# A change to a kernel

A Trainium2 kernel in Tile. Each change is traced through the code before it is run; then its result is given, and at the end why.

## The inputs

The reference program's inputs, by name, type and shape:

~~~text
L0_attn_x: float32 [4, 1024, 1024]
L0_attn_Wq: float32 [1024, 1024]
L0_attn_Wv: float32 [1024, 1024]
L0_attn_Wg: float32 [1024, 1024]
L0_attn_Wo: float32 [1024, 1024]
L0_attn_beta: float32 [16]
L0_attn_ln_g: float32 [1024]
L0_attn_ln_b: float32 [1024]
L0_ffn_router_w: float32 [64, 1024]
L0_ffn_w1: float32 [64, 384, 1024]
L0_ffn_v1: float32 [64, 384, 1024]
L0_ffn_w2: float32 [64, 384, 1024]
~~~

## The kernel

This version passes the check below.

~~~python
from contextlib import ExitStack
import concourse.bass as bass
import concourse.tile as tile
from concourse import mybir
from concourse._compat import with_exitstack
from concourse.masks import make_identity
F32 = mybir.dt.float32
I32 = mybir.dt.int32
AF = mybir.ActivationFunctionType
ALU = mybir.AluOpType
AX = mybir.AxisListType
PSUM = bass.MemoryType.PSUM
DRAM = bass.MemoryType.DRAM
P = 128
B, S, D = 4, 1024, 1024
NTOK = B * S
KD = D // P
KH = KD // 2
SH = S // 2
NM = SH // P
E, K, F, C = 64, 8, 384, 128
KF = F // P
ROW = D + E
NROW = NTOK + C
EPS = 1e-5
EXP_MIN = -87.3
TAKEN = -1.0e30
NSLOT = 7
BLOCKS = ((0, 0), (1, 0), (1, 1), (0, 1))
def left_sums(eng, t):
    eng.tensor_tensor(t[:, 4], t[:, 3], t[:, 2], ALU.add)
    eng.tensor_tensor(t[:, 5], t[:, 4], t[:, 0], ALU.subtract)
    eng.tensor_tensor(t[:, 3], t[:, 0], t[:, 3], ALU.subtract)
    eng.tensor_tensor(t[:, 6], t[:, 1], t[:, 5], ALU.subtract)
def right_sums(eng, blocks, new):
    t3 = blocks["T3"] = new("T3")
    eng.tensor_tensor(t3, blocks["B22"], blocks["B12"], ALU.subtract)
    t1 = blocks["T1"] = blocks.pop("B12")
    eng.tensor_tensor(t1, t1, blocks["B11"], ALU.subtract)
    t2 = blocks["T2"] = new("T2")
    eng.tensor_tensor(t2, blocks["B22"], t1, ALU.subtract)
    t4 = blocks["T4"] = new("T4")
    eng.tensor_tensor(t4, blocks["B21"], t2, ALU.subtract)
def product(nc, psum, pool, lhs, blocks, c11, c12, c22, name):
    def acc(ps, slot, right, start, stop):
        for k in range(KH):
            nc.tensor.matmul(
                ps,
                lhsT=lhs[:, slot, k, :],
                rhs=blocks[right][:, k, :],
                start=start and k == 0,
                stop=stop and k == KH - 1,
                skip_group_check=True,
            )
    def copied(ps, part):
        t = pool.tile([P, SH], F32, tag="sc", name=f"sc{part}_{name}")
        nc.scalar.copy(t, ps)
        return t
    a = psum.tile([P, SH], F32, tag="a", name=f"pa_{name}")
    acc(a, 0, "B11", True, True)
    s1 = copied(a, 1)
    b = psum.tile([P, SH], F32, tag="b", name=f"pb_{name}")
    acc(b, 1, "B21", True, True)
    nc.vector.tensor_tensor(c11, b, s1, ALU.add)
    c = psum.tile([P, SH], F32, tag="c", name=f"pc_{name}")
    acc(c, 4, "T1", True, True)
    s5 = copied(c, 5)
    acc(a, 5, "T2", False, True)
    s2 = copied(a, 2)
    acc(c, 6, "B22", False, True)
    nc.vector.tensor_tensor(c12, c, s2, ALU.add)
    acc(a, 3, "T3", False, True)
    nc.vector.tensor_tensor(c22, a, s5, ALU.add)
    acc(a, 2, "T4", False, True)
    return a
@with_exitstack
def kernel_body(
    ctx: ExitStack,
    tc: tile.TileContext,
    x: bass.AP,
    wq: bass.AP,
    wv: bass.AP,
    wg: bass.AP,
    wo: bass.AP,
    beta: bass.AP,
    ln_g: bass.AP,
    ln_b: bass.AP,
    router: bass.AP,
    w1: bass.AP,
    v1: bass.AP,
    w2: bass.AP,
    out: bass.AP,
):
    nc = tc.nc
    const = ctx.enter_context(tc.tile_pool(name="const", bufs=1))
    dram = ctx.enter_context(tc.tile_pool(name="dram", bufs=1, space=DRAM))
    rows = dram.tile([NROW, ROW], F32, name="rows")
    gated = dram.tile([B, NM, P, 4, KH, P], F32, name="gated")
    wsum = dram.tile([3, NM, P, NSLOT, KH, P], F32, name="wsum")
    ident = const.tile([P, P], F32, name="ident")
    make_identity(nc, ident)
    idx = const.tile([P, E], I32, name="idx")
    attn_and_routing(
        tc, const, ident, rows, gated, wsum, idx, x, (wv, wq, wg), beta, ln_g, ln_b, router, out
    )
    experts_and_output(tc, ident, rows, gated, idx, wo, w1, v1, w2, out)
@with_exitstack
def attn_and_routing(
    ctx, tc, const, ident, rows, gated, wsum, idx, x, wvqg, beta, ln_g, ln_b, router, out
):
    nc = tc.nc
    xpool = ctx.enter_context(tc.tile_pool(name="x", bufs=4))
    quarter = ctx.enter_context(tc.tile_pool(name="quarter", bufs=8))
    wpool = ctx.enter_context(tc.tile_pool(name="attn_w", bufs=2))
    one = ctx.enter_context(tc.tile_pool(name="one", bufs=1))
    line = ctx.enter_context(tc.tile_pool(name="line", bufs=5))
    scratch = ctx.enter_context(tc.tile_pool(name="scratch", bufs=4))
    small = ctx.enter_context(tc.tile_pool(name="small", bufs=2))
    ps_p = ctx.enter_context(tc.tile_pool(name="ps_p", bufs=2, space=PSUM))
    ps_t = ctx.enter_context(tc.tile_pool(name="ps_t", bufs=1, space=PSUM))
    ps_r = ctx.enter_context(tc.tile_pool(name="ps_r", bufs=1, space=PSUM))
    lam = one.tile([P, KD], F32, name="lam")
    nc.scalar.dma_start(out=lam, in_=beta)
    nc.scalar.activation(lam, lam, AF.Sigmoid)
    g_sb = one.tile([P, KD], F32, name="g_sb")
    nc.scalar.dma_start(out=g_sb, in_=ln_g)
    b_sb = one.tile([P, KD], F32, name="b_sb")
    nc.scalar.dma_start(out=b_sb, in_=ln_b)
    r_sb = one.tile([P, KD, E], F32, name="r_sb")
    nc.scalar.dma_start(out=r_sb, in_=router)
    eps = one.tile([P, 1], F32, name="eps")
    nc.gpsimd.memset(eps, EPS)
    mean_w = one.tile([P, P], F32, name="mean_w")
    nc.gpsimd.memset(mean_w, 1.0 / D)
    zero = line.tile([P, D], F32, tag="line", name="zero")
    nc.vector.memset(zero, 0.0)
    nc.gpsimd.dma_start(out=rows[NTOK:NROW, 0:D], in_=zero)
    nc.gpsimd.dma_start(out=rows[NTOK:NROW, D:ROW], in_=zero[:, 0:E])
    nc.gpsimd.dma_start(out=out[NTOK:NROW, :], in_=zero)
    key_i = line.tile([E, S], I32, tag="line", name="key_i")
    nc.gpsimd.iota(key_i, pattern=[[-B, S]], base=0, channel_multiplier=0)
    key0 = one.tile([E, S], F32, name="key0")
    nc.vector.tensor_copy(key0, key_i)
    best = one.tile([E, C], F32, name="best")
    nc.vector.memset(best, 0.0)
    quarters = {}
    sels = {}
    def prep(b, h):
        blocks = quarters.setdefault(b, {})
        xs = []
        mv = small.tile([P, NM, 2], F32, tag="mv", name=f"mv_{b}_{h}")
        for j in range(NM):
            t = xpool.tile([P, D], F32, tag="x", name=f"x_{b}_{h}_{j}")
            r0 = b * S + h * SH + j * P
            nc.sync.dma_start(out=t, in_=x[r0 : r0 + P, :])
            st = small.tile([P, 2, 6], F32, tag="st", name=f"st_{b}_{h}_{j}")
            for i in range(2):
                nc.vector.bn_stats(st[:, i, :], t[:, i * 512 : (i + 1) * 512])
            nc.vector.bn_aggr(mv[:, j, :], st)
            xs.append(t)
        rs = small.tile([P, NM], F32, tag="rs", name=f"rs_{b}_{h}")
        nc.scalar.activation(rs, mv[:, :, 1], AF.Sqrt, bias=eps)
        nc.vector.reciprocal(rs, rs)
        for i in range(2):
            blocks[f"B{i + 1}{h + 1}"] = quarter.tile(
                [P, KH, SH], F32, tag="quarter", name=f"xT_{b}_{h}_{i}"
            )
        for j, t in enumerate(xs):
            nc.vector.tensor_scalar(
                t, t, mv[:, j, 0:1], rs[:, j : j + 1], ALU.subtract, ALU.mult
            )
            r0 = b * S + h * SH + j * P
            nc.gpsimd.dma_start(out=rows[r0 : r0 + P, 0:D], in_=t)
            for i in range(2):
                pt = ps_t.tile([P, KH, P], F32, tag="t", name=f"pt_{b}_{h}_{j}_{i}")
                for k in range(KH):
                    c = i * KH + k
                    nc.tensor.transpose(pt[:, k, :], t[:, c * P : (c + 1) * P], ident)
                nc.scalar.copy(blocks[f"B{i + 1}{h + 1}"][:, :, j * P : (j + 1) * P], pt)
    def route(b, h):
        blocks = quarters[b]
        lg = ps_r.tile([P, NM, E], F32, tag="r", name=f"lg_{b}_{h}")
        for i in range(2):
            for j in range(NM):
                for k in range(KH):
                    nc.tensor.matmul(
                        lg[:, j, :],
                        lhsT=blocks[f"B{i + 1}{h + 1}"][:, k, j * P : (j + 1) * P],
                        rhs=r_sb[:, i * KH + k, :],
                        start=(i == 0 and j == 0 and k == 0),
                        stop=(i == 1 and j == NM - 1 and k == KH - 1),
                        skip_group_check=True,
                    )
        wide = [P, NM, E]
        mx = small.tile([P, NM], F32, tag="mx", name=f"mx_{b}_{h}")
        nc.vector.tensor_reduce(mx, lg, AX.X, ALU.max)
        sh = small.tile(wide, F32, tag="sh", name=f"sh_{b}_{h}")
        nc.vector.tensor_tensor(sh, lg, mx.unsqueeze(2).to_broadcast(wide), ALU.subtract)
        nc.vector.tensor_scalar(sh, sh, EXP_MIN, None, ALU.max)
        sel = small.tile(wide, F32, tag="sel", name=f"sel_{b}_{h}")
        for j in range(NM):
            top = small.tile([P, K], F32, tag="top", name=f"top_{b}_{h}_{j}")
            nc.vector.max(top, sh[:, j, :])
            nc.vector.match_replace(sel[:, j, :], top, sh[:, j, :], TAKEN)
        nc.vector.tensor_tensor(sel, sel, sh, ALU.is_lt)
        nc.scalar.activation(sh, sh, AF.Exp)
        nc.vector.tensor_tensor(sh, sh, sel, ALU.mult)
        sm = small.tile([P, NM], F32, tag="sm", name=f"sm_{b}_{h}")
        nc.vector.tensor_reduce(sm, sh, AX.X, ALU.add)
        nc.vector.reciprocal(sm, sm)
        nc.vector.tensor_tensor(sh, sh, sm.unsqueeze(2).to_broadcast(wide), ALU.mult)
        r0 = b * S + h * SH
        nc.gpsimd.dma_start(
            out=rows[r0 : r0 + SH, D:ROW].rearrange("(j p) e -> p j e", p=P), in_=sh
        )
        sels[b, h] = sel
    def take(b):
        cur = one.tile([E, C + S], F32, tag="cur", name=f"cur_{b}")
        for h in range(2):
            sT = ps_r.tile([E, SH], F32, tag="r", name=f"sT_{b}_{h}")
            for j in range(NM):
                nc.tensor.transpose(
                    sT[:, j * P : (j + 1) * P], sels[b, h][:, j, :], ident
                )
            cols = slice(h * SH, (h + 1) * SH)
            nc.vector.scalar_tensor_tensor(
                cur[:, C + h * SH : C + (h + 1) * SH],
                key0[:, cols],
                float(NTOK - b),
                sT,
                ALU.add,
                ALU.mult,
            )
        nc.vector.tensor_copy(cur[:, 0:C], best)
        for r in range(C // 8):
            eight = best[:, r * 8 : r * 8 + 8]
            nc.vector.max(eight, cur)
            if r < C // 8 - 1:
                nc.vector.match_replace(cur, eight, cur, 0.0)
    def sums(b):
        right_sums(
            nc.vector,
            quarters[b],
            lambda n: quarter.tile([P, KH, SH], F32, tag="quarter", name=f"x{n}_{b}"),
        )
    def load_block(to, w, i, c0, n):
        nc.sync.dma_start(
            out=to,
            in_=w[i * SH : (i + 1) * SH, c0 : c0 + n].rearrange("(k p) n -> p k n", p=P),
        )
    def weights(b, w, m):
        t = wpool.tile([P, NSLOT, KH, P], F32, tag="w", name=f"w_{b}_{w}_{m}")
        if b == 0:
            for slot, (i, o) in enumerate(BLOCKS):
                load_block(t[:, slot], wvqg[w], i, o * SH + m * P, P)
            left_sums(nc.gpsimd, t)
            nc.sync.dma_start(out=wsum[w, m], in_=t)
        else:
            nc.sync.dma_start(out=t, in_=wsum[w, m])
        return t
    H0, H1 = slice(0, SH), slice(SH, S)
    def states(b, m):
        lo = line.tile([P, S], F32, tag="line", name=f"lo_{b}_{m}")
        hi = line.tile([P, S], F32, tag="line", name=f"hi_{b}_{m}")
        c21 = product(
            nc, ps_p, scratch, weights(b, 0, m), quarters[b],
            lo[:, H0], lo[:, H1], hi[:, H1], f"v_{b}_{m}",
        )
        def scan(to, of, c, initial):
            decay = lam[:, c : c + 1].to_broadcast([P, to.shape[-1]])
            nc.vector.tensor_tensor_scan(to, decay, of, initial, ALU.mult, ALU.add)
        scan(lo, lo, m, 0.0)
        scan(hi[:, H0], c21, m + KH, 0.0)
        scan(hi[:, H1], hi[:, H1], m + KH, hi[:, SH - 1 : SH])
        return lo, hi
    for h in range(2):
        prep(0, h)
        route(0, h)
    sums(0)
    for b in range(B):
        nc.sync.dma_start(out=out[b * S : (b + 1) * S, :], in_=x[b * S : (b + 1) * S, :])
        y = one.tile([P, KD, S], F32, tag="y", name=f"y_{b}")
        shift = one.tile([P, S], F32, tag="shift", name=f"shift_{b}")
        sum1 = one.tile([P, S], F32, tag="sum1", name=f"sum1_{b}")
        sum2 = one.tile([P, S], F32, tag="sum2", name=f"sum2_{b}")
        def all_channels(t, h, name):
            ps = ps_r.tile([P, SH], F32, tag="r", name=name)
            nc.tensor.matmul(
                ps, lhsT=mean_w, rhs=t[:, h * SH : (h + 1) * SH], start=True, stop=True
            )
            return ps
        for m in range(NM):
            lo, hi = states(b, m)
            c21 = product(
                nc, ps_p, scratch, weights(b, 1, m), quarters[b],
                y[:, m, H0], y[:, m, H1], y[:, m + KH, H1], f"q_{b}_{m}",
            )
            nc.vector.tensor_tensor(y[:, m + KH, H0], c21, hi[:, H0], ALU.mult)
            nc.vector.tensor_tensor(y[:, m, :], y[:, m, :], lo, ALU.mult)
            nc.vector.tensor_tensor(y[:, m + KH, H1], y[:, m + KH, H1], hi[:, H1], ALU.mult)
            if m == 0:
                nc.gpsimd.tensor_tensor(sum1, y[:, 0, :], y[:, KH, :], ALU.add)
                for h, cols in enumerate((H0, H1)):
                    ps = all_channels(sum1, h, f"sh_{b}_{h}")
                    nc.scalar.activation(shift[:, cols], ps, AF.Copy, scale=float(NM))
            for i, c in enumerate((m, m + KH)):
                nc.vector.tensor_tensor(y[:, c, :], y[:, c, :], shift, ALU.subtract)
                sq = line.tile([P, S], F32, tag="line", name=f"sq_{b}_{c}")
                if m == 0 and i == 0:
                    nc.scalar.activation(sum2, y[:, c, :], AF.Square)
                    continue
                nc.scalar.activation(sq, y[:, c, :], AF.Square)
                nc.gpsimd.tensor_tensor(sum2, sum2, sq, ALU.add)
                nc.gpsimd.tensor_tensor(
                    sum1, y[:, 0, :] if m == 0 else sum1, y[:, c, :], ALU.add
                )
            if m == 0 and b + 1 < B:
                prep(b + 1, 0)
                route(b + 1, 0)
        mean = one.tile([P, S], F32, tag="shift", name=f"mean_{b}")
        rstd = one.tile([P, S], F32, tag="rstd", name=f"rstd_{b}")
        for h, cols in enumerate((H0, H1)):
            ps = all_channels(sum1, h, f"mean_{b}_{h}")
            nc.scalar.copy(mean[:, cols], ps)
        nc.scalar.activation(rstd, mean, AF.Square)
        for h, cols in enumerate((H0, H1)):
            ps = all_channels(sum2, h, f"var_{b}_{h}")
            nc.vector.tensor_tensor(rstd[:, cols], ps, rstd[:, cols], ALU.subtract)
        nc.scalar.activation(rstd, rstd, AF.Sqrt, bias=eps)
        nc.vector.reciprocal(rstd, rstd)
        for m in range(NM):
            if m == NM - 1 and b + 1 < B:
                prep(b + 1, 1)
                route(b + 1, 1)
                sums(b + 1)
            lo = line.tile([P, S], F32, tag="line", name=f"glo_{b}_{m}")
            hi = line.tile([P, S], F32, tag="line", name=f"ghi_{b}_{m}")
            c21 = product(
                nc, ps_p, scratch, weights(b, 2, m), quarters[b],
                lo[:, H0], lo[:, H1], hi[:, H1], f"g_{b}_{m}",
            )
            nc.scalar.activation(hi[:, H0], c21, AF.Silu)
            nc.scalar.activation(lo, lo, AF.Silu)
            nc.scalar.activation(hi[:, H1], hi[:, H1], AF.Silu)
            for i, (c, gate) in enumerate(((m, lo), (m + KH, hi))):
                yc = y[:, c, :]
                nc.vector.tensor_tensor(yc, yc, mean, ALU.subtract)
                nc.vector.scalar_tensor_tensor(
                    yc, yc, g_sb[:, c : c + 1], rstd, ALU.mult, ALU.mult
                )
                nc.vector.scalar_tensor_tensor(
                    yc, yc, b_sb[:, c : c + 1], gate, ALU.add, ALU.mult
                )
                for h in range(2):
                    slot = (0, 1)[i] if h == 0 else (3, 2)[i]
                    nc.gpsimd.dma_start(
                        out=gated[b, :, :, slot, m, :].rearrange("u p j -> p u j"),
                        in_=yc[:, h * SH : (h + 1) * SH].rearrange("p (u j) -> p u j", u=NM),
                    )
        take(b)
    kT = ps_r.tile([P, E], F32, tag="r", name="kT")
    nc.tensor.transpose(kT, best, ident[0:E, 0:E])
    spare_i = small.tile([P, 1], I32, tag="spare_i", name="spare_i")
    nc.gpsimd.iota(spare_i, pattern=[[0, 1]], base=NTOK - NTOK // B, channel_multiplier=1)
    spare = small.tile([P, 1], F32, tag="spare", name="spare")
    nc.vector.tensor_copy(spare, spare_i)
    t_i = small.tile([P, E], I32, tag="t_i", name="t_i")
    nc.vector.tensor_scalar(t_i, kT, -1.0, float(NTOK), ALU.mult, ALU.add)
    b_i = small.tile([P, E], I32, tag="b_i", name="b_i")
    nc.vector.tensor_scalar(b_i, t_i, B - 1, 10, ALU.bitwise_and, ALU.logical_shift_left)
    s_i = small.tile([P, E], I32, tag="s_i", name="s_i")
    nc.vector.tensor_scalar(s_i, t_i, 2, None, ALU.logical_shift_right)
    r_f = small.tile([P, E], F32, tag="r_f", name="r_f")
    nc.vector.tensor_tensor(r_f, b_i, s_i, ALU.add)
    empty = small.tile([P, E], F32, tag="empty", name="empty")
    nc.vector.tensor_scalar(empty, kT, 0.0, spare, ALU.is_equal, ALU.mult)
    nc.vector.tensor_tensor(idx, r_f, empty, ALU.add)
@with_exitstack
def experts_and_output(ctx, tc, ident, rows, gated, idx, wo, w1, v1, w2, out):
    nc = tc.nc
    wpool = ctx.enter_context(tc.tile_pool(name="exp_w", bufs=6))
    opool = ctx.enter_context(tc.tile_pool(name="out_w", bufs=1))
    ypool = ctx.enter_context(tc.tile_pool(name="gated", bufs=2))
    xpool = ctx.enter_context(tc.tile_pool(name="xg", bufs=2))
    work = ctx.enter_context(tc.tile_pool(name="work", bufs=2))
    scratch = ctx.enter_context(tc.tile_pool(name="o_scratch", bufs=4))
    ps_p = ctx.enter_context(tc.tile_pool(name="ps_o", bufs=1, space=PSUM))
    ps_t = ctx.enter_context(tc.tile_pool(name="ps_et", bufs=1, space=PSUM))
    ps_h = ctx.enter_context(tc.tile_pool(name="ps_eh", bufs=1, space=PSUM))
    ps_y = ctx.enter_context(tc.tile_pool(name="ps_ey", bufs=2, space=PSUM))
    def load(e):
        ts = []
        for n, w in (("w1", w1), ("v1", v1), ("w2", w2)):
            t = wpool.tile([P, KD * F], F32, tag="w", name=f"{n}_{e}")
            nc.sync.dma_start(out=t, in_=w[e])
            ts.append(t)
        return [
            t.rearrange("p (k f) -> p k f", k=k) for t, k in zip(ts, (KD, KD, KF))
        ]
    def gather(e):
        xg = xpool.tile([P, ROW], F32, tag="xg", name=f"xg_{e}")
        nc.gpsimd.indirect_dma_start(
            out=xg,
            out_offset=None,
            in_=rows,
            in_offset=bass.IndirectOffsetOnAxis(ap=idx[:, e : e + 1], axis=0),
        )
        wt = work.tile([P, 1], F32, tag="wt", name=f"wt_{e}")
        nc.gpsimd.tensor_copy(wt, xg[:, D + e : D + e + 1])
        return xg, wt
    def turned(e, xg):
        xT = work.tile([P, KD, P], F32, tag="xgT", name=f"xgT_{e}")
        for h in range(2):
            pt = ps_t.tile([P, 4, P], F32, tag="t", name=f"ept_{e}_{h}")
            for q in range(4):
                k = h * 4 + q
                nc.tensor.transpose(pt[:, q, :], xg[:, k * P : (k + 1) * P], ident)
            nc.scalar.copy(xT[:, h * 4 : h * 4 + 4, :], pt)
        return xT
    def hidden(e, xT, t1, tv):
        ph = []
        for n, w in enumerate((t1, tv)):
            ps = ps_h.tile([P, F], F32, tag=f"h{n}", name=f"h{n}_{e}")
            for k in range(KD):
                nc.tensor.matmul(
                    ps, lhsT=xT[:, k, :], rhs=w[:, k, :], start=(k == 0), stop=(k == KD - 1)
                )
            ph.append(ps)
        act = work.tile([P, F], F32, tag="act", name=f"act_{e}")
        nc.scalar.activation(act, ph[0], AF.Silu)
        nc.vector.tensor_tensor(act, act, ph[1], ALU.mult)
        return act
    def output(e, wt, act, t2):
        hT = work.tile([P, KF, P], F32, tag="hT", name=f"hT_{e}")
        pt = ps_t.tile([P, KF, P], F32, tag="t", name=f"hpt_{e}")
        for j in range(KF):
            nc.tensor.transpose(pt[:, j, :], act[:, j * P : (j + 1) * P], ident)
        nc.vector.tensor_copy(hT, pt)
        ys = xpool.tile([P, D], F32, tag="ys", name=f"ys_{e}")
        for h in range(2):
            cols = slice(h * 512, (h + 1) * 512)
            ps = ps_y.tile([P, 512], F32, tag="y", name=f"y_{e}_{h}")
            for j in range(KF):
                nc.tensor.matmul(
                    ps, lhsT=hT[:, j, :], rhs=t2[:, j, cols], start=(j == 0), stop=(j == KF - 1)
                )
            nc.vector.tensor_scalar(ys[:, cols], ps, wt, None, ALU.mult)
        nc.gpsimd.indirect_dma_start(
            out=out,
            out_offset=bass.IndirectOffsetOnAxis(ap=idx[:, e : e + 1], axis=0),
            in_=ys,
            in_offset=None,
            compute_op=ALU.add,
        )
    wo_b = {}
    def wo_block(name):
        return opool.tile([P, KH, SH], F32, tag=f"wo_{name}", name=f"wo_{name}")
    def load_block(to, w, i, c0, n):
        nc.sync.dma_start(
            out=to,
            in_=w[i * SH : (i + 1) * SH, c0 : c0 + n].rearrange("(k p) n -> p k n", p=P),
        )
    def load_wo():
        for name, (i, o) in zip(("B11", "B21", "B22", "B12"), BLOCKS):
            wo_b[name] = wo_block(name)
            load_block(wo_b[name], wo, i, o * SH, SH)
        right_sums(nc.vector, wo_b, wo_block)
    def load_gated(u):
        t = ypool.tile([P, NSLOT, KH, P], F32, tag="gated", name=f"gated_{u}")
        nc.sync.dma_start(out=t[:, 0:4], in_=gated[u // NM, u % NM])
        return t
    def project(u, t):
        b, m = u // NM, u % NM
        left_sums(nc.vector, t)
        lo = xpool.tile([P, D], F32, tag="o", name=f"olo_{u}")
        hi = xpool.tile([P, D], F32, tag="o", name=f"ohi_{u}")
        c21 = product(
            nc, ps_p, scratch, t, wo_b, lo[:, 0:SH], lo[:, SH:D], hi[:, SH:D], f"o_{u}"
        )
        nc.scalar.copy(hi[:, 0:SH], c21)
        for h, o in enumerate((lo, hi)):
            r0 = b * S + h * SH + m * P
            nc.gpsimd.dma_start(out=out[r0 : r0 + P, :], in_=o, accum_op=ALU.add)
    loaded, gathered = {}, {}
    def fetch(e):
        if e < E:
            loaded[e], gathered[e] = load(e), gather(e)
    units = B * NM
    per = E // units
    fetch(0)
    load_wo()
    y_next = load_gated(0)
    fetch(1)
    turn = turned(0, gathered[0][0])
    before = None
    for e in range(E):
        act = hidden(e, turn, loaded[e][0], loaded[e][1])
        fetch(e + 2)
        if e + 1 < E:
            turn = turned(e + 1, gathered[e + 1][0])
        if before is not None:
            output(*before)
        before = (e, gathered.pop(e)[1], act, loaded.pop(e)[2])
        if e % per == per - 1:
            u = e // per
            t, y_next = y_next, load_gated(u + 1) if u + 1 < units else None
            project(u, t)
    output(*before)
def kernel(**inputs):
    import numpy as np
    import concourse.bacc as bacc
    from concourse.bass_utils import run_bass_kernel_spmd
    a = {name: np.asarray(v) for name, v in inputs.items()}
    def channels(v):
        return v.reshape(KD, P).T
    def up(w):
        return w.reshape(E, F, KD, P).transpose(0, 3, 2, 1).reshape(E, P, KD * F)
    beta = a["L0_attn_beta"]
    given = {
        "x": a["L0_attn_x"].reshape(NTOK, D),
        "wq": a["L0_attn_Wq"],
        "wv": a["L0_attn_Wv"],
        "wg": a["L0_attn_Wg"],
        "wo": a["L0_attn_Wo"],
        "beta": channels(np.repeat(beta, D // beta.shape[0])),
        "ln_g": channels(a["L0_attn_ln_g"]),
        "ln_b": channels(a["L0_attn_ln_b"]),
        "router": a["L0_ffn_router_w"].reshape(E, KD, P).transpose(2, 1, 0),
        "w1": up(a["L0_ffn_w1"]),
        "v1": up(a["L0_ffn_v1"]),
        "w2": a["L0_ffn_w2"].reshape(E, KF, P, D).transpose(0, 2, 1, 3).reshape(E, P, KF * D),
    }
    nc = bacc.Bacc("TRN2", target_bir_lowering=False, num_devices=1)
    arrays, args = {}, []
    for name, v in given.items():
        v = np.ascontiguousarray(v)
        arrays[f"in_{name}_dram"] = v
        args.append(
            nc.dram_tensor(
                f"in_{name}_dram", v.shape, mybir.dt.from_np(v.dtype), kind="ExternalInput"
            ).ap()
        )
    args.append(nc.dram_tensor("out_0_dram", (NROW, D), F32, kind="ExternalOutput").ap())
    with tile.TileContext(nc) as tc:
        kernel_body(tc, *args)
    r = run_bass_kernel_spmd(nc, [arrays], core_ids=[0])
    return r.results[0]["out_0_dram"][0:NTOK].reshape(B, S, D)
~~~

## The check

Each version is built for the chip and then run in the instruction-level simulator with its race detector on. The run must end, and the outputs must be finite and agree with the reference within bounds. A version can fail by a data race, a semaphore race, a deadlock, NaN or inf, wrong values, a read of memory that it has not written, or a refusal by the build. The simulator fills memory that was never written with NaN and refuses most reads of bytes that still belong to an earlier tile. Tile gives a tile its slot at its first write; tiles of one tag take their slots in the order in which the code first writes them, while other ready work may be reordered; a deadlock over slots is found when the kernel is built. The race detector takes semaphore waits and drains, with what follows from them, as order. Queue order serves between TensorE's matmuls and transposes, except in the row-tile case below; on another engine it does not order a compute instruction's write after an earlier compute instruction's read, whatever the distance. It also counts as data races, when nothing orders them, two engines on one PSUM bank and 32-partition quadrant, reads included; two matmuls from different row tiles of one tiling mode into one bank and quadrant; and two Pool instructions in which different Q7 cores both read or both write the same 16 partitions, the cores being counted from each operand's start partition. A wait on an engine's compute instruction covers its earlier compute instructions. Most reads of SBUF or PSUM bytes last written under another tensor's name are refused, padding included.

## Change 1, to the kernel above

~~~diff
--- before.py
+++ after.py
@@ -41,7 +41,7 @@
     eng.tensor_tensor(t2, blocks["B22"], t1, ALU.subtract)
     t4 = blocks["T4"] = new("T4")
     eng.tensor_tensor(t4, blocks["B21"], t2, ALU.subtract)
-def product(nc, psum, pool, lhs, blocks, c11, c12, c22, name):
+def product(nc, psum, pool, lhs, blocks, c11, c12, c22, then, before, name):
     def acc(ps, slot, right, start, stop):
         for k in range(KH):
             nc.tensor.matmul(
@@ -61,6 +61,8 @@
     s1 = copied(a, 1)
     b = psum.tile([P, SH], F32, tag="b", name=f"pb_{name}")
     acc(b, 1, "B21", True, True)
+    if before is not None:
+        before()
     nc.vector.tensor_tensor(c11, b, s1, ALU.add)
     c = psum.tile([P, SH], F32, tag="c", name=f"pc_{name}")
     acc(c, 4, "T1", True, True)
@@ -71,8 +73,10 @@
     nc.vector.tensor_tensor(c12, c, s2, ALU.add)
     acc(a, 3, "T3", False, True)
     nc.vector.tensor_tensor(c22, a, s5, ALU.add)
-    acc(a, 2, "T4", False, True)
-    return a
+    def rest():
+        acc(a, 2, "T4", False, True)
+        then(a)
+    return rest
 @with_exitstack
 def kernel_body(
     ctx: ExitStack,
@@ -109,11 +113,11 @@
     ctx, tc, const, ident, rows, gated, wsum, idx, x, wvqg, beta, ln_g, ln_b, router, out
 ):
     nc = tc.nc
-    xpool = ctx.enter_context(tc.tile_pool(name="x", bufs=4))
-    quarter = ctx.enter_context(tc.tile_pool(name="quarter", bufs=8))
+    xpool = ctx.enter_context(tc.tile_pool(name="x", bufs=2))
+    quarter = ctx.enter_context(tc.tile_pool(name="quarter", bufs=9))
     wpool = ctx.enter_context(tc.tile_pool(name="attn_w", bufs=2))
     one = ctx.enter_context(tc.tile_pool(name="one", bufs=1))
-    line = ctx.enter_context(tc.tile_pool(name="line", bufs=5))
+    line = ctx.enter_context(tc.tile_pool(name="line", bufs=7))
     scratch = ctx.enter_context(tc.tile_pool(name="scratch", bufs=4))
     small = ctx.enter_context(tc.tile_pool(name="small", bufs=2))
     ps_p = ctx.enter_context(tc.tile_pool(name="ps_p", bufs=2, space=PSUM))
@@ -194,7 +198,7 @@
         wide = [P, NM, E]
         mx = small.tile([P, NM], F32, tag="mx", name=f"mx_{b}_{h}")
         nc.vector.tensor_reduce(mx, lg, AX.X, ALU.max)
-        sh = small.tile(wide, F32, tag="sh", name=f"sh_{b}_{h}")
+        sh = one.tile(wide, F32, tag="sh", name=f"sh_{b}_{h}")
         nc.vector.tensor_tensor(sh, lg, mx.unsqueeze(2).to_broadcast(wide), ALU.subtract)
         nc.vector.tensor_scalar(sh, sh, EXP_MIN, None, ALU.max)
         sel = small.tile(wide, F32, tag="sel", name=f"sel_{b}_{h}")
@@ -259,24 +263,14 @@
             nc.sync.dma_start(out=t, in_=wsum[w, m])
         return t
     H0, H1 = slice(0, SH), slice(SH, S)
-    def states(b, m):
-        lo = line.tile([P, S], F32, tag="line", name=f"lo_{b}_{m}")
-        hi = line.tile([P, S], F32, tag="line", name=f"hi_{b}_{m}")
-        c21 = product(
-            nc, ps_p, scratch, weights(b, 0, m), quarters[b],
-            lo[:, H0], lo[:, H1], hi[:, H1], f"v_{b}_{m}",
-        )
-        def scan(to, of, c, initial):
-            decay = lam[:, c : c + 1].to_broadcast([P, to.shape[-1]])
-            nc.vector.tensor_tensor_scan(to, decay, of, initial, ALU.mult, ALU.add)
-        scan(lo, lo, m, 0.0)
-        scan(hi[:, H0], c21, m + KH, 0.0)
-        scan(hi[:, H1], hi[:, H1], m + KH, hi[:, SH - 1 : SH])
-        return lo, hi
+    def scan(to, of, c, initial):
+        decay = lam[:, c : c + 1].to_broadcast([P, to.shape[-1]])
+        nc.vector.tensor_tensor_scan(to, decay, of, initial, ALU.mult, ALU.add)
     for h in range(2):
         prep(0, h)
         route(0, h)
     sums(0)
+    left = None
     for b in range(B):
         nc.sync.dma_start(out=out[b * S : (b + 1) * S, :], in_=x[b * S : (b + 1) * S, :])
         y = one.tile([P, KD, S], F32, tag="y", name=f"y_{b}")
@@ -289,34 +283,77 @@
                 ps, lhsT=mean_w, rhs=t[:, h * SH : (h + 1) * SH], start=True, stop=True
             )
             return ps
+        def states(m, left):
+            lo = line.tile([P, S], F32, tag="line", name=f"lo_{b}_{m}")
+            hi = line.tile([P, S], F32, tag="line", name=f"hi_{b}_{m}")
+            def then(c21):
+                scan(lo, lo, m, 0.0)
+                scan(hi[:, H0], c21, m + KH, 0.0)
+                scan(hi[:, H1], hi[:, H1], m + KH, hi[:, SH - 1 : SH])
+            left = product(
+                nc, ps_p, scratch, weights(b, 0, m), quarters[b],
+                lo[:, H0], lo[:, H1], hi[:, H1], then, left, f"v_{b}_{m}",
+            )
+            return lo, hi, left
+        def queries(m, lo, hi, left):
+            def then(c21):
+                nc.vector.tensor_tensor(y[:, m + KH, H0], c21, hi[:, H0], ALU.mult)
+                nc.vector.tensor_tensor(y[:, m, :], y[:, m, :], lo, ALU.mult)
+                nc.vector.tensor_tensor(y[:, m + KH, H1], y[:, m + KH, H1], hi[:, H1], ALU.mult)
+                if m == 0:
+                    nc.gpsimd.tensor_tensor(sum1, y[:, 0, :], y[:, KH, :], ALU.add)
+                    for h, cols in enumerate((H0, H1)):
+                        ps = all_channels(sum1, h, f"sh_{b}_{h}")
+                        nc.scalar.activation(shift[:, cols], ps, AF.Copy, scale=float(NM))
+                for i, c in enumerate((m, m + KH)):
+                    nc.vector.tensor_tensor(y[:, c, :], y[:, c, :], shift, ALU.subtract)
+                    if m == 0 and i == 0:
+                        nc.scalar.activation(sum2, y[:, c, :], AF.Square)
+                        continue
+                    sq = line.tile([P, S], F32, tag="line", name=f"sq_{b}_{c}")
+                    nc.scalar.activation(sq, y[:, c, :], AF.Square)
+                    nc.gpsimd.tensor_tensor(sum2, sum2, sq, ALU.add)
+                    nc.gpsimd.tensor_tensor(
+                        sum1, y[:, 0, :] if m == 0 else sum1, y[:, c, :], ALU.add
+                    )
+            return product(
+                nc, ps_p, scratch, weights(b, 1, m), quarters[b],
+                y[:, m, H0], y[:, m, H1], y[:, m + KH, H1], then, left, f"q_{b}_{m}",
+            )
+        def gates(m, left):
+            lo = line.tile([P, S], F32, tag="line", name=f"glo_{b}_{m}")
+            hi = line.tile([P, S], F32, tag="line", name=f"ghi_{b}_{m}")
+            def then(c21):
+                nc.scalar.activation(hi[:, H0], c21, AF.Silu)
+                nc.scalar.activation(lo, lo, AF.Silu)
+                nc.scalar.activation(hi[:, H1], hi[:, H1], AF.Silu)
+                for i, (c, gate) in enumerate(((m, lo), (m + KH, hi))):
+                    yc = y[:, c, :]
+                    nc.vector.tensor_tensor(yc, yc, mean, ALU.subtract)
+                    nc.vector.scalar_tensor_tensor(
+                        yc, yc, g_sb[:, c : c + 1], rstd, ALU.mult, ALU.mult
+                    )
+                    nc.vector.scalar_tensor_tensor(
+                        yc, yc, b_sb[:, c : c + 1], gate, ALU.add, ALU.mult
+                    )
+                    for h in range(2):
+                        slot = (0, 1)[i] if h == 0 else (3, 2)[i]
+                        nc.gpsimd.dma_start(
+                            out=gated[b, :, :, slot, m, :].rearrange("u p j -> p u j"),
+                            in_=yc[:, h * SH : (h + 1) * SH].rearrange("p (u j) -> p u j", u=NM),
+                        )
+            return product(
+                nc, ps_p, scratch, weights(b, 2, m), quarters[b],
+                lo[:, H0], lo[:, H1], hi[:, H1], then, left, f"g_{b}_{m}",
+            )
         for m in range(NM):
-            lo, hi = states(b, m)
-            c21 = product(
-                nc, ps_p, scratch, weights(b, 1, m), quarters[b],
-                y[:, m, H0], y[:, m, H1], y[:, m + KH, H1], f"q_{b}_{m}",
-            )
-            nc.vector.tensor_tensor(y[:, m + KH, H0], c21, hi[:, H0], ALU.mult)
-            nc.vector.tensor_tensor(y[:, m, :], y[:, m, :], lo, ALU.mult)
-            nc.vector.tensor_tensor(y[:, m + KH, H1], y[:, m + KH, H1], hi[:, H1], ALU.mult)
-            if m == 0:
-                nc.gpsimd.tensor_tensor(sum1, y[:, 0, :], y[:, KH, :], ALU.add)
-                for h, cols in enumerate((H0, H1)):
-                    ps = all_channels(sum1, h, f"sh_{b}_{h}")
-                    nc.scalar.activation(shift[:, cols], ps, AF.Copy, scale=float(NM))
-            for i, c in enumerate((m, m + KH)):
-                nc.vector.tensor_tensor(y[:, c, :], y[:, c, :], shift, ALU.subtract)
-                sq = line.tile([P, S], F32, tag="line", name=f"sq_{b}_{c}")
-                if m == 0 and i == 0:
-                    nc.scalar.activation(sum2, y[:, c, :], AF.Square)
-                    continue
-                nc.scalar.activation(sq, y[:, c, :], AF.Square)
-                nc.gpsimd.tensor_tensor(sum2, sum2, sq, ALU.add)
-                nc.gpsimd.tensor_tensor(
-                    sum1, y[:, 0, :] if m == 0 else sum1, y[:, c, :], ALU.add
-                )
+            lo, hi, left = states(m, left)
+            left = queries(m, lo, hi, left)
             if m == 0 and b + 1 < B:
                 prep(b + 1, 0)
                 route(b + 1, 0)
+        left()
+        left = None
         mean = one.tile([P, S], F32, tag="shift", name=f"mean_{b}")
         rstd = one.tile([P, S], F32, tag="rstd", name=f"rstd_{b}")
         for h, cols in enumerate((H0, H1)):
@@ -333,46 +370,24 @@
                 prep(b + 1, 1)
                 route(b + 1, 1)
                 sums(b + 1)
-            lo = line.tile([P, S], F32, tag="line", name=f"glo_{b}_{m}")
-            hi = line.tile([P, S], F32, tag="line", name=f"ghi_{b}_{m}")
-            c21 = product(
-                nc, ps_p, scratch, weights(b, 2, m), quarters[b],
-                lo[:, H0], lo[:, H1], hi[:, H1], f"g_{b}_{m}",
-            )
-            nc.scalar.activation(hi[:, H0], c21, AF.Silu)
-            nc.scalar.activation(lo, lo, AF.Silu)
-            nc.scalar.activation(hi[:, H1], hi[:, H1], AF.Silu)
-            for i, (c, gate) in enumerate(((m, lo), (m + KH, hi))):
-                yc = y[:, c, :]
-                nc.vector.tensor_tensor(yc, yc, mean, ALU.subtract)
-                nc.vector.scalar_tensor_tensor(
-                    yc, yc, g_sb[:, c : c + 1], rstd, ALU.mult, ALU.mult
-                )
-                nc.vector.scalar_tensor_tensor(
-                    yc, yc, b_sb[:, c : c + 1], gate, ALU.add, ALU.mult
-                )
-                for h in range(2):
-                    slot = (0, 1)[i] if h == 0 else (3, 2)[i]
-                    nc.gpsimd.dma_start(
-                        out=gated[b, :, :, slot, m, :].rearrange("u p j -> p u j"),
-                        in_=yc[:, h * SH : (h + 1) * SH].rearrange("p (u j) -> p u j", u=NM),
-                    )
+            left = gates(m, left)
         take(b)
+    left()
     kT = ps_r.tile([P, E], F32, tag="r", name="kT")
     nc.tensor.transpose(kT, best, ident[0:E, 0:E])
-    spare_i = small.tile([P, 1], I32, tag="spare_i", name="spare_i")
+    spare_i = small.tile([P, 1], I32, tag="rs", name="spare_i")
     nc.gpsimd.iota(spare_i, pattern=[[0, 1]], base=NTOK - NTOK // B, channel_multiplier=1)
-    spare = small.tile([P, 1], F32, tag="spare", name="spare")
+    spare = small.tile([P, 1], F32, tag="mx", name="spare")
     nc.vector.tensor_copy(spare, spare_i)
-    t_i = small.tile([P, E], I32, tag="t_i", name="t_i")
+    t_i = line.tile([P, E], I32, tag="line", name="t_i")
     nc.vector.tensor_scalar(t_i, kT, -1.0, float(NTOK), ALU.mult, ALU.add)
-    b_i = small.tile([P, E], I32, tag="b_i", name="b_i")
+    b_i = line.tile([P, E], I32, tag="line", name="b_i")
     nc.vector.tensor_scalar(b_i, t_i, B - 1, 10, ALU.bitwise_and, ALU.logical_shift_left)
-    s_i = small.tile([P, E], I32, tag="s_i", name="s_i")
+    s_i = line.tile([P, E], I32, tag="line", name="s_i")
     nc.vector.tensor_scalar(s_i, t_i, 2, None, ALU.logical_shift_right)
-    r_f = small.tile([P, E], F32, tag="r_f", name="r_f")
+    r_f = line.tile([P, E], F32, tag="line", name="r_f")
     nc.vector.tensor_tensor(r_f, b_i, s_i, ALU.add)
-    empty = small.tile([P, E], F32, tag="empty", name="empty")
+    empty = line.tile([P, E], F32, tag="line", name="empty")
     nc.vector.tensor_scalar(empty, kT, 0.0, spare, ALU.is_equal, ALU.mult)
     nc.vector.tensor_tensor(idx, r_f, empty, ALU.add)
 @with_exitstack
@@ -474,13 +489,14 @@
         left_sums(nc.vector, t)
         lo = xpool.tile([P, D], F32, tag="o", name=f"olo_{u}")
         hi = xpool.tile([P, D], F32, tag="o", name=f"ohi_{u}")
-        c21 = product(
-            nc, ps_p, scratch, t, wo_b, lo[:, 0:SH], lo[:, SH:D], hi[:, SH:D], f"o_{u}"
-        )
-        nc.scalar.copy(hi[:, 0:SH], c21)
-        for h, o in enumerate((lo, hi)):
-            r0 = b * S + h * SH + m * P
-            nc.gpsimd.dma_start(out=out[r0 : r0 + P, :], in_=o, accum_op=ALU.add)
+        def then(c21):
+            nc.scalar.copy(hi[:, 0:SH], c21)
+            for h, o in enumerate((lo, hi)):
+                r0 = b * S + h * SH + m * P
+                nc.gpsimd.dma_start(out=out[r0 : r0 + P, :], in_=o, accum_op=ALU.add)
+        return product(
+            nc, ps_p, scratch, t, wo_b, lo[:, 0:SH], lo[:, SH:D], hi[:, SH:D], then, None, f"o_{u}"
+        )
     loaded, gathered = {}, {}
     def fetch(e):
         if e < E:
@@ -492,7 +508,7 @@
     y_next = load_gated(0)
     fetch(1)
     turn = turned(0, gathered[0][0])
-    before = None
+    before = left = None
     for e in range(E):
         act = hidden(e, turn, loaded[e][0], loaded[e][1])
         fetch(e + 2)
@@ -504,7 +520,11 @@
         if e % per == per - 1:
             u = e // per
             t, y_next = y_next, load_gated(u + 1) if u + 1 < units else None
-            project(u, t)
+            left = project(u, t)
+        elif e % per == 0 and left is not None:
+            left()
+            left = None
+    left()
     output(*before)
 def kernel(**inputs):
     import numpy as np
~~~

### Trace

1. Hunks in diff order.
- `product`: new `then` and `before` arguments. `before()` runs after the `b` group; the last group and its consumer move into `rest`. Touches PSUM tags a, b, c.
- Pools: `x` bufs 4 to 2, `quarter` 8 to 9, `line` 5 to 7.
- `route`: `sh` moves from `small` (2 slots) to `one` (1 slot), 1024 B.
- `states`, `queries`, `gates`: closures in the batch loop. `left()` runs after the four query units and once after the last batch. The first square takes no `sq` tile.
- Tail: `spare_i` and `spare` share tags `rs` and `mx`; `t_i` to `empty` share `line`.
- Experts: `project` returns its rest, run on the next even expert and once after the loop.

2. Does the attention stage fit? In bytes per partition:
- ident and idx: 768.
- x: 2×4096 = 8192. quarter: 9×8192 = 73728. attn_w: 2×14336 = 28672.
- `one`, small tiles rounded up to 32: lam, g, b 96; r_sb 2048; eps 32; mean_w 512; key0 4096; best 512; cur 4608; y 32768; shift, sum1, sum2, rstd 16384; sh 1024. Together 62080.
- line: 7×4096 = 28672. scratch: 4×2048 = 8192.
- small: 2×(mv 32, st 64, rs 32, mx 32, sel 1024, top 32, sm 32) = 2496.
The total is 212800. The Trainium skill's SBUF page gives about 208 KiB usable, which is 212992. That leaves very little, but it fits if 32 B rounding is the rule. PSUM stays at 6+1+1 banks and 3+1+2+2 banks.

3. Can `product` hold the previous `a` open? With `ps_p` bufs=2, the earlier `a` keeps one slot and the new `a` takes the other. In `acc(a, 2, "T4", False, True)` the bank still belongs to the earlier unit, and no other group's start lands in it. The experts have one slot for `a`, but `left()` is written at even e, before `project` at odd e. The banks do not clash.

4. Do two `x` slots suffice for `prep`, which the diff leaves alone? First trip, b=0, h=0. The first loop makes four tiles under tag "x": `t = xpool.tile([P, D], F32, tag="x", ...)`, `nc.sync.dma_start(out=t, ...)`, two `bn_stats`, `nc.vector.bn_aggr(mv[:, j, :], st)`, `xs.append(t)`.
- j=0: x_0_0_0 takes slot 0.
- j=1: x_0_0_1 takes slot 1.
- j=2: the DMA is the first write of x_0_0_2 and needs a free slot.

5. When is slot 0 freed? The second loop, `for j, t in enumerate(xs)`, still uses x_0_0_0: `nc.vector.tensor_scalar(t, t, mv[:, j, 0:1], rs[:, j : j + 1], ...)`, then the DMA to `rows`, then eight transposes. A release follows all of a tile's accessors, so slot 0 stays held until those have run.

6. Could x_0_0_0's normalisation run before the load of x_0_0_2? It reads `rs`, written by `nc.scalar.activation(rs, mv[:, :, 1], AF.Sqrt, bias=eps)`. This is one instruction that reads the variance of all four j. It therefore needs `bn_aggr` for j=2 and j=3, hence the loads of x_0_0_2 and x_0_0_3. The chain is: load x_0_0_2, waits for the release of x_0_0_0 or x_0_0_1, waits for its `tensor_scalar`, waits for `rs`, waits for `bn_aggr` j=2, waits for the load of x_0_0_2.

7. Does reordering break the circle? Every edge is a data dependence or a slot dependence. x_0_0_1 is held by the same `rs`. With bufs=4 the four tiles were resident together and no edge led back. With bufs=2 the first `prep` call already stalls, and so would a middle one, `prep(1, 1)`, and the last. Three slots would stall too. No hunk rewrites `prep` to load tiles a second time. The finding is a certain slot cycle, met while the build schedules.

8. `quarter`: one batch holds B11, B21, B22, T1 (in B12's tile), T2, T3, T4, which is 7. `prep(b + 1, 0)` adds 2, making 9 against the earlier constant of 8. The earlier form resolves because g_{b}_3's first group is B11's last reader and needs only an `a` slot and a weight slot, so B11's slot can pass on early. Nine slots hold the set outright.

9. Do the deferred closures see the right objects? `gates(3, left)` leaves its `rest` for the next batch, after `y = one.tile(... name=f"y_{b}")` has been executed again. `then` in `gates` looks up `y` and `b` in the enclosing function when it is called, inside product v_{b+1}_0. Its `lo`, `hi` and `m` are locals of `gates` and stay right. `mean` and `rstd` are not yet rebound at that call.
For b=0, `yc = y[:, c, :]` with c=3 is then y_1, whose channels nothing has written. `nc.vector.tensor_tensor(yc, yc, mean, ALU.subtract)` reads it, and the result goes to `gated[1, ...]`. `gated[0]` never receives local channel blocks 3 and 7. This is a second fault, a read of bytes not written under y_1's name, independent of steps 4 to 7.

10. Are the query closures exposed likewise? The `rest` for m=0, 1, 2 runs within the same b, and the fourth runs at the explicit `left()` before `mean`. Their `y`, `shift`, `sum1` and `sum2` are current. The square for m=0, i=0 writes `sum2` directly, and the later additions read it after that write.

11. `sh` with one slot: each `route` ends with the DMA into `rows`, and the next `sh` waits for it. No line ties that DMA to a later `sh`, so it only costs time. In the tail, `spare_i` [P,1] fits the 16 B tag `rs`, and the five [P,E] tiles in `line` need at most five of its seven slots; the final `left()` precedes them.

12. Experts: the `then` in `project` binds `b`, `m`, `lo`, `hi` per call, because they are locals of `project`. Unit 0 is projected at e=1 and finished at e=2; unit 31 is projected at e=63 and finished by the final `left()`. Two "o" tiles per unit against two slots: the next unit's `lo` comes after the earlier `then`, so the slots pass on.

13. Weighing. The slot cycle in `prep` is certain on every schedule and is found when the kernel is built. The late-bound `y` would only show at a later stage, as a read of unwritten or foreign bytes, if the build went through. The space sum is tight but within the limit. The forecast is a deadlock over the two `x` slots in the first `prep(0, 0)`, with the unwritten read as the fault behind it.

Verdict before the run: it deadlocks (chance of passing: 2 in 100).

### Result

The version deadlocked.

~~~text
DeadlockException: Deadlock detected!
Tile x_0_0_2_136 (needed by I-137, InstDMACopy from kernel.py::159) is waiting for a slot of tag 'x' of pool 'x' (bufs=2); all of that tag's slots are held by x_0_0_0_124, x_0_0_1_130.
Tile w_0_0_1_673 (needed by I-674, InstDMACopy from kernel.py::251) is waiting for a slot of tag 'w' of pool 'attn_w' (bufs=2); all of that tag's slots are held by w_0_0_0_427, w_0_1_0_473.
If the tiles on a line above must be live at the same time, raise bufs= for their tag or give some of them another tag.
  line 564, in kernel: with tile.TileContext(nc) as tc:
~~~

## Trying a fix

Steps 4 to 7 found this circle: `x_0_0_2_136` waits at bufs=2 for `x_0_0_0_124` or `x_0_0_1_130`, both held for the shared `rs`. Computing `rs` per j frees each x tile without more space; the weight line is likely its consequence. Step 9's late `y` is bound too.

~~~diff
--- before.py
+++ after.py
@@ -152,5 +152,9 @@
     def prep(b, h):
         blocks = quarters.setdefault(b, {})
-        xs = []
+        rs = small.tile([P, NM], F32, tag="rs", name=f"rs_{b}_{h}")
+        for i in range(2):
+            blocks[f"B{i + 1}{h + 1}"] = quarter.tile(
+                [P, KH, SH], F32, tag="quarter", name=f"xT_{b}_{h}_{i}"
+            )
         mv = small.tile([P, NM, 2], F32, tag="mv", name=f"mv_{b}_{h}")
         for j in range(NM):
@@ -162,13 +166,6 @@
                 nc.vector.bn_stats(st[:, i, :], t[:, i * 512 : (i + 1) * 512])
             nc.vector.bn_aggr(mv[:, j, :], st)
-            xs.append(t)
-        rs = small.tile([P, NM], F32, tag="rs", name=f"rs_{b}_{h}")
-        nc.scalar.activation(rs, mv[:, :, 1], AF.Sqrt, bias=eps)
-        nc.vector.reciprocal(rs, rs)
-        for i in range(2):
-            blocks[f"B{i + 1}{h + 1}"] = quarter.tile(
-                [P, KH, SH], F32, tag="quarter", name=f"xT_{b}_{h}_{i}"
-            )
-        for j, t in enumerate(xs):
+            nc.scalar.activation(rs[:, j : j + 1], mv[:, j, 1:2], AF.Sqrt, bias=eps)
+            nc.vector.reciprocal(rs[:, j : j + 1], rs[:, j : j + 1])
             nc.vector.tensor_scalar(
                 t, t, mv[:, j, 0:1], rs[:, j : j + 1], ALU.subtract, ALU.mult
@@ -274,4 +271,5 @@
     for b in range(B):
         nc.sync.dma_start(out=out[b * S : (b + 1) * S, :], in_=x[b * S : (b + 1) * S, :])
+        take(b)
         y = one.tile([P, KD, S], F32, tag="y", name=f"y_{b}")
         shift = one.tile([P, S], F32, tag="shift", name=f"shift_{b}")
@@ -324,5 +322,5 @@
             lo = line.tile([P, S], F32, tag="line", name=f"glo_{b}_{m}")
             hi = line.tile([P, S], F32, tag="line", name=f"ghi_{b}_{m}")
-            def then(c21):
+            def then(c21, b=b, y=y):
                 nc.scalar.activation(hi[:, H0], c21, AF.Silu)
                 nc.scalar.activation(lo, lo, AF.Silu)
@@ -372,5 +370,4 @@
                 sums(b + 1)
             left = gates(m, left)
-        take(b)
     left()
     kT = ps_r.tile([P, E], F32, tag="r", name="kT")
~~~

Each x tile now depends only on its own statistics, so two slots suffice; space stays at 212800 B. Step 11 missed another circle: `sh_1_1` waits for `sh_1_0`, then `sel_1_0`, `sel_0_0`, `sT_0_0` and `lg_1_1`, which waits for `sh_1_1`. An early `take(b)` frees `sel` first. Bound `b` and `y` keep batch ends correct. Nine quarter slots pass on through g_b_3. The tight slot and space counts remain the risk, though the recount finds no circle. Chance of passing: 84 in 100.

The patched version passed the check.

The pass confirms that two "x" slots suffice once Sqrt and reciprocal are issued per j; the patched version was not run on a chip. The patch cures the fault and keeps the deferred groups and all pool counts. It gives up the single Sqrt over four tiles and moves `take(b)` from the end of the batch to its start. The bound `b` and `y` and the early `take(b)` were not tested alone.

## Why change 1 failed

The rule that decides the case is that a slot is freed only after all accessors of its tile, so a tile must not need, for its own release, anything made from a later tile of its tag when no further slot is free. It comes from how Tile releases tiles. Before the change, four "x" slots protected `prep`: NM = 4 tiles were resident together, and the one Sqrt could wait for all of them.

On a chip. The build stops while the instructions are being ordered, so no program exists and nothing reaches a chip.

The trace in hindsight. Steps 4 to 7 decided it: the single `rs` instruction ties the first tile's release to the third load.

Step 12 is false in "Unit 0 is projected at e=1 and finished at e=2; unit 31". With units = 16 and per = 4, `project` runs at e % 4 == 3 and `left()` at e % 4 == 0: unit 0 is projected at e=3 and finished at e=4, and the last is unit 15.

Step 11 is false in "No line ties that DMA to a later `sh`" and in "so it only costs time", as the forecast of the try says. The circle closes because tag "sel" has two slots, held by `sel_0_0` and `sel_0_1` until `take(0)`, and tag "r" has one, which `lg_1_1` takes before `sT_0_0`. Two slots for `sh` had let `lg_1_1` be released without `sh_1_0`. No printed run reached this circle; the patched version avoids it by writing `take(b)` before `prep(b + 1, 0)`.

Step 9's late-bound `y` and `b` follow from the code; their failure was not run. The patched version fixes both names when `gates` is called. The pass also settles step 2's doubt about the limit, since the space sum is unchanged.

To carry over. When a change cuts a pool's `bufs`, count the tiles of the tag that one instruction ties together, such as a statistic over all of them that must exist before any is released, and follow the waits through other tags as well. When it also defers a closure past a loop trip, check which names the closure looks up at call time.
